# A change to a kernel

A Trainium2 kernel in raw Bass. Each change is traced through the code before it is run; then its result is given, and at the end why.

## The inputs

From the reference program:

~~~python
kernel_name = 'mk_hybrid_d2_jaxref_r8_5c1448'
~~~

The reference program's inputs, by name, type and shape:

~~~text
L0_attn_a_hidden_states: float32 [8, 256, 256]
L0_attn_a_q_a_w: float32 [192, 256]
L0_attn_a_q_a_ln_w: float32 [192]
L0_attn_a_q_b_w: float32 [3072, 192]
L0_attn_a_kv_a_w: float32 [128, 256]
L0_attn_a_kv_a_ln_w: float32 [64]
L0_attn_a_kv_b_w: float32 [4096, 64]
L0_attn_a_o_w: float32 [256, 2048]
L0_attn_b_Wq: float32 [256, 2048]
L0_attn_b_Wk: float32 [256, 2048]
L0_attn_b_Wv: float32 [256, 2048]
L0_attn_b_Wa: float32 [256, 16]
L0_attn_b_ba: float32 [16]
L0_attn_b_Wb: float32 [256, 16]
L0_attn_b_bb: float32 [16]
L0_attn_b_Wg: float32 [256, 2048]
L0_attn_b_Wo: float32 [2048, 256]
L0_attn_b_conv_q_w: float32 [2048, 1, 4]
L0_attn_b_conv_q_b: float32 [2048]
L0_attn_b_conv_k_w: float32 [2048, 1, 4]
L0_attn_b_conv_k_b: float32 [2048]
L0_attn_b_conv_v_w: float32 [2048, 1, 4]
L0_attn_b_conv_v_b: float32 [2048]
L0_attn_b_ln_w: float32 [128]
L0_attn_b_ln_b: float32 [128]
L0_ffn_weight: float32 [256, 256]
L0_ffn_bias: float32 [256]
L1_attn_a_Wq_a: float32 [256, 192]
L1_attn_a_q_norm_w: float32 [192]
L1_attn_a_Wq_b: float32 [192, 3072]
L1_attn_a_Wk_rope: float32 [256, 64]
L1_attn_a_Wkv_a: float32 [256, 64]
L1_attn_a_kv_norm_w: float32 [64]
L1_attn_a_Wkv_b: float32 [64, 4096]
L1_attn_a_Wo: float32 [2048, 256]
L1_attn_b_Wq: float32 [256, 256]
L1_attn_b_bq: float32 [256]
L1_attn_b_Wk: float32 [256, 256]
L1_attn_b_bk: float32 [256]
L1_attn_b_Wv: float32 [256, 256]
L1_attn_b_bv: float32 [256]
L1_attn_b_Wo: float32 [256, 256]
L1_attn_b_bo: float32 [256]
L1_ffn_ln1_w: float32 [256]
L1_ffn_ln2_w: float32 [256]
L1_ffn_Wq: float32 [256, 256]
L1_ffn_Wk: float32 [256, 256]
L1_ffn_Wv: float32 [256, 256]
L1_ffn_Wo: float32 [256, 256]
L1_ffn_A: float32 [256, 16]
L1_ffn_B: float32 [16, 1024]
L1_ffn_W_in_base: float32 [1024, 256]
L1_ffn_W_up_base: float32 [1024, 256]
L1_ffn_W_down: float32 [256, 1024]
~~~

## The kernel

This version passes the check below. Parts that the changes do not touch are left out, as marked.

~~~python
import concourse.bass as bass
from concourse import mybir
from collections import namedtuple
from contextlib import ExitStack
F32 = mybir.dt.float32
BF16 = mybir.dt.bfloat16
ALU = mybir.AluOpType
ACT = mybir.ActivationFunctionType
AX = mybir.AxisListType
P = 128
NB = 8
T = 256
NT = T // P
D = 256
KC = D // P
H = 16
# ... lines 17 to 20 left out
        self.sem = ctx.enter_context(nc.semaphore(name))
        self.per, self.base = per, 0
# ... lines 23 to 28 left out
class Core:
    def __init__(self, ctx, nc, ins):
        def sb(name, shape, dt=F32):
            return ctx.enter_context(nc.sbuf_tensor(name, shape, dt))
# ... lines 33 to 44 left out
        self.xn = sb("xn", [P, NT, D])
        self.xnT = sb("xnT", [P, KC, T])
        self.banks = ctx.enter_context(nc.psum_tensor("bank", [P, 8, 512], F32))
        self.bank = [self.banks[:, i] for i in range(8)]
# ... lines 49 to 58 left out
        self.ln_rstd = sig("ln_rstd", 1)
        self.ln_out = sig("ln_out", NT)
        self.xnT_in_psum = sig("xnT_in_psum", 1)
        self.xnT_ready = sig("xnT_ready", 1)
        self.x_updated = sig("x_updated", 1)
    def ln_ran(self, batches):
        for s in (self.ln_stats, self.ln_mv, self.ln_var, self.ln_rstd, self.ln_out,
                  self.xnT_in_psum, self.xnT_ready):
            s.ran(batches)
        self.x_updated.ran(NB)
class Overlay:
    def __init__(self, nc):
        self.nc = nc
        self.base = self.next = -(-nc.sbuf_base // 32) * 32
    def __call__(self, name, shape, dt=F32):
        columns = 1
        for extent in shape[1:]:
            columns *= extent
        tensor = self.nc.alloc_sbuf_tensor_at(name, shape, dt, offset=self.next)
        self.next += -(-columns * mybir.dt.size(dt) // 32) * 32
        return tensor
class Weights:
    def __init__(self, core, ctx, name, prefix):
        self.core, self.ctx, self.name, self.prefix = core, ctx, name, prefix
# ... lines 83 to 93 left out
    def wait(self, eng):
        eng.wait_ge(self.loaded, 16 * len(self.jobs))
def load_inputs(core):
    nc, ins = core.nc, core.ins
    with nc.Block() as block:
        @block.sync
        def _(sp):
            sp.dma_start(core.x[:, 0], ins["x"][0]).then_inc(core.ready, 16)
            sp.dma_start(core.ident[:], ins["ident"][:]).then_inc(core.ready, 16)
            sp.dma_start(core.mask[:], ins["mask"][:]).then_inc(core.ready, 16)
        @block.vector
        def _(dve):
            for s in (core.ln_stats, core.ln_mv, core.ln_var, core.ln_out):
                s.prime(dve, 1)
            core.x_updated.prime(dve, 2)
            dve.wait_ge(core.ready, 16 * 3)
            nc.vector.tensor_copy(core.ident_bf[:], core.ident[:])
        @block.gpsimd
        def _(pool):
            core.ln_rstd.prime(pool, 1)
            nc.gpsimd.memset(core.minus_half[:], -0.5)
            nc.gpsimd.memset(core.ones_row[:], 1.0)
        @block.scalar
        def _(act):
            core.xnT_ready.prime(act, 1)
        @block.tensor
        def _(pe):
            core.xnT_in_psum.prime(pe, 1)
def ln_stats_dve(core, dve, it, b):
    nc = core.nc
    for t in range(NT):
        nc.vector.bn_stats(core.stats[:, t], core.x[:, b, t]).then_inc(core.ln_stats.sem, 1)
    dve.wait_ge(*core.ln_stats(it, NT))
    nc.vector.memset(core.carrier[:], 0.0)
    for t in range(NT):
        nc.vector.bn_aggr(core.mean_var[:, t], core.stats[:, t]).then_inc(core.ln_mv.sem, 1)
    dve.wait_ge(*core.ln_mv(it, NT))
    nc.vector.tensor_scalar(core.var_eps[:], core.mean_var[:, :, 1], 1e-5, None,
                            ALU.add).then_inc(core.ln_var.sem, 1)
def ln_normalize_dve(core, dve, it, b):
    nc = core.nc
    dve.wait_ge(*core.ln_rstd(it, 1))
    dve.wait_ge(*core.xnT_in_psum(it, 0))
    for t in range(NT):
        nc.vector.tensor_scalar(core.xn[:, t], core.x[:, b, t], core.mean_var[:, t, 0:1],
                                core.rstd[:, t:t + 1], ALU.subtract,
                                ALU.mult).then_inc(core.ln_out.sem, 1)
def ln_rstd_pool(core, pool, it):
    pool.wait_ge(*core.ln_var(it, 1))
    pool.wait_ge(*core.ln_out(it, 0))
    core.nc.gpsimd.tensor_tensor(core.rstd[:], core.var_eps[:], core.minus_half[:, 0:NT],
                                 ALU.pow).then_inc(core.ln_rstd.sem, 1)
# ... lines 146 to 149 left out
def transpose_tokens_pe(core, bank, src, ready, it):
    out = bank[:, :].rearrange("p (c t) -> p c t", c=KC)
    for t in range(NT):
        for c in range(KC):
            last = core.nc.tensor.transpose(out[:, c, t * P:(t + 1) * P], src[:, t, c * P:(c + 1) * P],
                                            core.ident[:])
    return last
QL = 192
QL1 = QL - P
CL = 64
R = 64
LAT = QL + CL + 2 * R
PAIRS = H // 2
# ... lines 163 to 177 left out
        self.latT_ready = sig("latT_ready", 2)
# ... lines 179 to 194 left out
        sem = lambda name: ctx.enter_context(nc.semaphore(name))
# ... lines 196 to 208 left out
def prime_signals(core, prepared, looped):
    with core.nc.Block() as block:
        @block.gpsimd
        def _(pool):
            for s in prepared:
                s.prime(pool, 1)
            for s in looped:
                s.prime(pool, 2)
SCORE_COLS = 3 * P
AHEAD = 4
class Ternary:
    def __init__(self, ctx, core):
        nc = core.nc
        sem = lambda name: ctx.enter_context(nc.semaphore(name))
# ... lines 223 to 226 left out
        self.added = sem("t_added")
        self.w_rows = nc.dram_tensor("t_w_ste_rows", (P, KC, D), F32).ap()
WEIGHT_STEPS = 8
DELTA_AT = 2 * NB - 3
Opening = namedtuple("Opening", [
# ... lines 232 to 237 stand in the diff
    after_attention = call == 0
    done = call * NB
    staged = 4 * (call + 1)
# ... lines 241 to 248 left out
    with ExitStack() as ctx:
        def sb(name, shape, dt=F32):
            return ctx.enter_context(nc.sbuf_tensor(f"{tag}{name}", shape, dt))
# ... lines 252 to 271 left out
        if after_attention:
            w = sb("t_w", [P, KC, D])
# ... lines 274 to 280 stand in the diff
        w_out = sb("w_out", [P, PAIRS, D])
        z, up, down, wt = (w_out[:, 2 * n:2 * n + 2] for n in range(4))
# ... lines 283 to 286 left out
        probs = area[:, 0:AHEAD * SCORE_COLS].rearrange("p (a k) -> p a k", a=AHEAD)
        probsT = area[:, AHEAD * SCORE_COLS:AHEAD * SCORE_COLS + 8 * P].rearrange(
            "p (j k) -> p j k", j=2)
        oT = area[:, H * QL - 2 * T:H * QL].rearrange("p (j t) -> p j t", j=2)
# ... lines 291 to 294 left out
        values = sb("values", [P, 2, NT, CL])
# ... lines 296 to 300 left out
        nmax = sb("nmax", [P, AHEAD, NT])
        sums = sb("sums", [P, 2, 2, NT])
        recip = sb("recip", [P, 2, 2, NT])
# ... lines 304 to 323 left out
        def mla_stats_dve(dve, b):
# ... lines 325 to 327 left out
            else:
                dve.wait_ge(tern.added, done + b + 1)
            ln_stats_dve(core, dve, mla_at(b), b)
        def ternary_stats_dve(dve, b):
            if after_attention:
                dve.wait_ge(*core.x_updated(b, 1))
            ln_stats_dve(core, dve, ternary_at(b), b)
        def ternary_bias_pool(pool, b):
            pool.wait_ge(*core.ln_out(ternary_at(b), NT))
            pool.wait_ge(tern.loaded, 32 * (call + 1))
            nc.gpsimd.tensor_tensor(core.x[:, b], core.x[:, b],
                                    t_bias[:].broadcast_to([P, NT, D]), ALU.add)\
                .then_inc(tern.bias_added, 1)
# ... lines 341 to 348 left out
        def ternary_transposes_pe(pe, b):
            pe.wait_ge(*core.ln_out(ternary_at(b), NT))
# ... lines 351 to 356 left out
            elif after_attention or b > 0:
                pe.wait_ge(*g.latT_ready(latent_before(b), 2))
            transpose_tokens_pe(core, ternary_bank(b), core.xn, None, b)\
                .then_inc(core.xnT_in_psum.sem, 1)
        def ternary_copy_act(act, b):
            act.wait_ge(*core.xnT_in_psum(ternary_at(b), 1))
            if after_attention and b >= NB - 2:
                act.wait_ge(tern.y_in_psum, done + b)
            elif after_attention or b > 0:
                act.wait_ge(*g.lat_in_psum(latent_before(b), NT))
            nc.scalar.copy(ternary_xnT(b)[:].rearrange("p c t -> p (c t)"), ternary_bank(b)[:, :])\
                .then_inc(core.xnT_ready.sem, 1)
        def ternary_y_pe(pe, b):
            pe.wait_ge(*core.xnT_ready(ternary_at(b), 1))
            if after_attention:
                pe.wait_ge(tern.weight_step, WEIGHT_STEPS)
            else:
                pe.wait_ge(tern.loaded, 32 * (call + 1))
# ... lines 375 to 379 left out
            last.then_inc(tern.y_in_psum, 1)
        def ternary_add_dve(dve, b):
            dve.wait_ge(tern.y_in_psum, done + b + 1)
            dve.wait_ge(tern.bias_added, done + b + 1)
            xb = core.x[:, b].rearrange("p t d -> p (t d)")
            nc.vector.tensor_tensor(xb, xb, ternary_bank(b)[:, :], ALU.add)\
                .then_inc(tern.added, 1)
        def ternary_sum_pe(pe):
            pe.wait_ge(tern.ones_set, 1)
            pe.wait_ge(tern.row_sum_ready, 1)
            pe.wait_ge(*g.latT_ready(-1, 2))
            nc.tensor.matmul(b_prep[:, 0:1], ones[:], row_sum[:], start=True, stop=True)\
                .then_inc(tern.sum_in_psum, 1)
        def ternary_row_sum_dve(dve):
            dve.wait_ge(tern.loaded, 32)
            nc.vector.tensor_reduce(row_sum[:], w[:], AX.XY, ALU.add, apply_absolute_value=True)\
                .then_inc(tern.row_sum_ready, 1)
        def ternary_weight_dve(dve):
            step = tern.weight_step
            dve.wait_ge(tern.sum_in_psum, 1)
# ... lines 400 to 571 left out
        def project_pe(pe, n):
            it, p = n // PAIRS, n % PAIRS
            if p == 0:
                pe.wait_ge(*g.latT_ready(it - 1, 2))
# ... lines 576 to 653 left out
        def transposed_act(act, n, j):
# ... lines 655 to 658 left out
            nc.scalar.copy(probsT[:, j, lo:hi], b_pT[j][:, lo:hi]).then_inc(g.probsT_ready.sem, 1)
        def recip_dve(dve, n):
            dve.wait_ge(*g.probs_ready(0, 2 * n + 2))
            dve.wait_ge(*g.recip_spread(0, n - 1))
            nc.vector.reciprocal(recip[:, n % 2], sums[:, n % 2]).then_inc(g.recip_ready.sem, 1)
# ... lines 664 to 693 left out
        def project_out_pe(pe, n):
            it, p = n // PAIRS, n % PAIRS
            pe.wait_ge(*g.oT_ready(0, n + 1))
            if p == 0:
                pe.wait_ge(*core.x_updated(it, 0))
# ... lines 699 to 703 left out
        def residual_dve(dve, it):
            dve.wait_ge(*g.y_done(it, PAIRS))
            xb = core.x[:, it].rearrange("p t d -> p (t d)")
            nc.vector.tensor_tensor(xb, xb, b_y[:, :], ALU.add).then_inc(core.x_updated.sem, 1)
# ... lines 708 to 710 left out
        with nc.Block() as block:
            @block.sync
            def _(sp):
# ... lines 714 to 717 left out
                sp.dma_start(t_bias[:], ins["f0_b"].rearrange("(o n) d -> o n d", o=1)
                             .broadcast_to([P, 1, D])).then_inc(tern.loaded, 16)
                if after_attention:
                    sp.dma_start(w[:], ins["f0_w"][:]).then_inc(tern.loaded, 16)
                else:
                    sp.dma_start(w_ste[:], tern.w_rows).then_inc(tern.loaded, 16)
# ... lines 724 to 727 left out
                if after_attention:
                    for b in range(1, NB):
                        sp.dma_start(core.x[:, b], ins["x"][b]).then_inc(core.others_in, 16)
                for w_ in following:
                    w_.issue(sp)
                if after_attention:
                    sp.wait_ge(tern.weight_step, WEIGHT_STEPS)
                    sp.dma_start(tern.w_rows, w_ste[:]).then_inc(tern.w_stored, 16)
                    sp.wait_ge(tern.w_stored, 16)
                    opening.gates_sp(sp, 0)
                    opening.alpha_sp(sp, 0)
            @block.tensor
            def _(pe):
# ... lines 741 to 755 left out
                project_pe(pe, 0)
                project_pe(pe, 1)
# ... lines 758 to 763 stand in the diff
                    if n + 2 < PAIRS_ALL:
                        project_pe(pe, n + 2)
# ... lines 766 to 776 left out
                    if ternary_in(it) is not None:
                        if p == 6:
# ... lines 779 to 784 stand in the diff
                        opening.xnT_pe(pe, 0, 0)
                    if n <= PAIRS_ALL:
# ... lines 787 to 792 left out
                if after_attention:
                    pe.wait_ge(tern.added, NB - 1)
# ... lines 795 to 799 left out
            def _(dve):
# ... lines 801 to 819 left out
                rope_dve(dve, 0)
                rope_dve(dve, 1)
# ... lines 822 to 827 stand in the diff
                    if last_slot == 1:
                        ln_normalize_dve(core, dve, DELTA_AT, 0)
                    if it + 1 < NB and p == 1:
                        ln_normalize_dve(core, dve, mla_at(it + 1), it + 1)
# ... lines 832 to 850 left out
                    if ternary_in(it) is not None:
                        if p == 5:
# ... lines 853 to 858 stand in the diff
                    if last_slot == 2:
                        opening.set_up_dve(dve)
                    if 3 <= last_slot < PAIRS:
                        opening.taps_dve(dve, 0, last_slot - 3)
# ... lines 863 to 876 left out
            def _(act):
# ... lines 878 to 885 left out
                abs_act(act, 0)
                abs_act(act, 1)
# ... lines 888 to 893 stand in the diff
                    if n + 2 < PAIRS_ALL:
                        abs_act(act, n + 2)
                    if it + 1 < NB:
# ... lines 897 to 899 left out
                            prep_lat_act(act, it, [p - 2])
                        if p == 5:
# ... lines 902 to 907 stand in the diff
                        opening.xnT_act(act, 0, 0)
                    if last_slot == PAIRS:
                        opening.ab_act(act, 0)
                        opening.sigmoid_act(act, 0, 0)
# ... lines 912 to 927 left out
            def _(pool):
# ... lines 929 to 931 left out
                if after_attention:
                    nc.gpsimd.memset(ones[:], 1.0).then_inc(tern.ones_set, 1)
# ... lines 934 to 936 left out
                ln_rstd_pool(core, pool, mla_at(0))
                prep_latent_pool(pool, -1)
                if not after_attention:
                    ln_rstd_pool(core, pool, ternary_at(1))
# ... lines 941 to 946 stand in the diff
                    it, p = n // PAIRS, n % PAIRS
                    pool.wait_ge(*g.q_rope_ready(0, min(n + 2, PAIRS_ALL)))
# ... lines 949 to 951 left out
                    if n + 2 < PAIRS_ALL:
                        rope_pool(pool, n + 2)
# ... lines 954 to 959 stand in the diff
                        opening.set_up_pool(pool)
                    if ternary_in(it) is not None:
                        if p == 5:
                            ln_rstd_pool(core, pool, ternary_at(ternary_in(it)))
                        if p == 6:
                            ternary_bias_pool(pool, ternary_in(it))
                    spread_pool(pool, n)
                    pool.wait_ge(*g.recip_spread(0, n + 1))
                if after_attention:
                    opening.silu(pool, 0, 2)
                    opening.silu(pool, 0, 3)
# ... lines 971 to 977 stand in the diff
        g.probsT_ready.base += 2
GH = 4
# ... lines 980 to 993 left out
        sem = lambda name: ctx.enter_context(core.nc.semaphore(name))
# ... lines 995 to 1035 left out
def delta_sublayer(core, mla, tern, w):
    nc, ins = core.nc, core.ins
    with ExitStack() as ctx:
# ... lines 1039 to 1044 left out
        lay = Overlay(nc)
# ... lines 1046 to 1068 left out
        def set_up_pool(pool):
            pool.wait_ge(*mla.v_ready(NB - 2, 1))
            nc.gpsimd.memset(zeros[:], 0.0)
            nc.gpsimd.memset(decay[0][:, :, 0:1], 0.0).then_inc(g.set_up, 1)
# ... lines 1073 to 1079 left out
        def xnT_pe(pe, b, rounds):
            pe.wait_ge(*core.ln_out(ln_at(b), NT))
            need(pe, g.proj_out, rounds)
            transpose_tokens_pe(core, b_proj, core.xn, core.ln_out, ln_at(b))\
                .then_inc(core.xnT_in_psum.sem, 1)
        def xnT_act(act, b, rounds):
            act.wait_ge(*core.xnT_in_psum(ln_at(b), 1))
            need(act, g.proj_in_psum, rounds)
            need(act, g.ab_in_psum, b)
            nc.scalar.copy(core.xnT[:].rearrange("p c t -> p (c t)"), b_proj[:, :])\
                .then_inc(core.xnT_ready.sem, 1)
        def ab_pe(pe, b):
            bank = b_qk if b > 0 else b_proj
            if b == 0:
                w.wait(pe)
            pe.wait_ge(*core.xnT_ready(ln_at(b), 1))
# ... lines 1096 to 1112 left out
        def ab_act(act, b):
            if b == 0:
                w.wait(act)
# ... lines 1116 to 1207 left out
        def silu(eng, G, r):
# ... lines 1209 to 1290 left out
        opening = Opening(
# ... lines 1292 to 1295 left out
        def sb(name, shape, dt=F32):
            return ctx.enter_context(nc.sbuf_tensor(f"d_{name}", shape, dt))
        sb("opened", [P, (lay.next - lay.base) // 4])
# ... lines 1299 to 1314 left out
        o_n, oT, og = (sb(n, [P, GH, P]) for n in ("o_n", "oT", "og"))
        def v_pe(pe, u):
            G, h0, c, buf, tok = where(u)
            pe.wait_ge(g.qkv_ready, G * CONV + 6)
            need(pe, g.pT_ready, u)
            if u % CHUNKS == CHUNKS - 2 and u + 2 < UNITS:
                pe.wait_ge(g.ab_ready, u // CHUNKS + 2)
            elif u == 0:
                pe.wait_ge(g.ab_ready, 1)
            for j in range(GH):
                last = nc.tensor.transpose(b_qk[:, j * P:(j + 1) * P], vT[buf][:, j, tok],
                                           core.ident[:])
            last.then_inc(g.v_in_psum, 1)
# ... lines 1328 to 1332 left out
        def qk_pe(pe, u):
            G, h0, c, buf, tok = where(u)
            pe.wait_ge(g.qkv_ready, G * CONV + 4)
            pe.wait_ge(g.v_ready, u + 1)
            for j in range(GH):
                last = nc.tensor.matmul(b_qk[:, j * P:(j + 1) * P], kT[buf][:, j, tok],
                                        qT[buf][:, j, tok], start=True, stop=True)
            last.then_inc(g.qk_in_psum, 1)
# ... lines 1341 to 1589 left out
        with nc.Block() as block:
            @block.sync
            def _(sp):
                for u in range(UNITS - 1):
                    alpha_sp(sp, u + 1)
                    if u % CHUNKS == CHUNKS - 2 and u + 2 < UNITS:
                        gates_sp(sp, u // CHUNKS + 1)
            @block.tensor
            def _(pe):
# ... lines 1599 to 1650 left out
            def _(dve):
# ... lines 1652 to 1695 left out
            def _(act):
# ... lines 1697 to 1748 left out
            def _(pool):
                nc.gpsimd.memset(decay[1][:, :, 0:1], 0.0).then_inc(g.set_up, 1)
                pool.wait_ge(g.set_up, 2)
                nc.gpsimd.memset(tT[half(1), :, :, half(0)], 0.0).then_inc(g.set_up, 1)
                pool.wait_ge(g.set_up, 3)
                for u in range(UNITS + 1):
                    e, n, G = u - 1, u % CHUNKS, u // 2
                    ahead = G + 1 if G + 1 < ALL_GROUPS and u < UNITS else None
                    if u % 2 == 0 and u < UNITS:
                        silu(pool, G, 5)
                    if u % 2 == 1 and ahead is not None:
                        silu(pool, ahead, 2)
                    if e >= 0:
                        o_rstd_pool(pool, e)
                    if u % 2 == 0 and u < UNITS:
                        kq_pool(pool, G)
                    if u % 2 == 1 and ahead is not None:
                        silu(pool, ahead, 3)
                    if e >= 0:
                        og_pool(pool, e)
                    if u % 2 == 1 and ahead is not None:
                        silu(pool, ahead, 4)
                    if n == 3 and u + 5 < UNITS:
                        ln_rstd_pool(core, pool, ln_at(u // CHUNKS + 1))
        core.ln_ran(NB - 1)
HD = D // H
GS = 4
SETS = H // GS
ROUNDS = 2
# ... lines 1778 to 1780 left out
VW = 32
FFN, ROTARY = "F", "R"
ORDER = ([(FFN, b) for b in range(5)] +
# ... lines 1784 to 1786 left out
ITEMS = len(ORDER)
SLOTS = ITEMS * SETS
# ... lines 1789 to 1792 left out
STEPS_DEEP = 4
TOKENS_DEEP = 8
MOD_DEEP = 6
OT_DEEP = 4
def closing_jobs():
    jobs, waiting, credit, s = {}, [], 0.0, 0
    while s <= SLOTS or waiting:
# ... lines 1800 to 1812 left out
JOBS = closing_jobs()
ALL_SLOTS = max(JOBS) + 3
class Small:
    def __init__(self, ctx, core):
        sem = lambda name: ctx.enter_context(core.nc.semaphore(name))
        self.sumsq_ready, self.var2_ready = sem("sumsq_ready"), sem("var2_ready")
        self.rms2_ready, self.r_ready = sem("rms2_ready"), sem("r_ready")
        self.residual_added, self.residual_done = sem("residual_added"), sem("s_residual_done")
        self.v_in_psum, self.v_ready = sem("sv_in_psum"), sem("sv_ready")
        self.qk_in_psum, self.qk_ready = sem("qk_in_psum"), sem("qk_ready")
        self.biased, self.shuffled = sem("qk_biased"), sem("qk_shuffled")
# ... lines 1824 to 1828 left out
        self.pv_in_psum, self.turned = sem("spv_in_psum"), sem("s_turned")
        self.recip_ready, self.scaled = sem("s_recip_ready"), sem("s_scaled")
        self.oT_ready = sem("s_oT_ready")
        self.mod_in_psum, self.tanh_ready, self.modh_ready = (sem("mod_in_psum"), sem("tanh_ready"),
                                                              sem("modh_ready"))
        self.gate_up_in_psum, self.gate_tanh = sem("gate_up_in_psum"), sem("gate_tanh")
# ... lines 1835 to 1841 stand in the diff
    w.v = w.load("wv", [P, KC, D])
    w.o = w.load("wo", [P, KC, D])
    w.own_rows = w.load("own_rows", [P, 2])
    if ffn:
        w.a = w.load("wa", [P, KC, P])
        w.ln1, w.ln2 = w.load("ln1", [P, KC]), w.load("ln2", [P, KC])
        w.w_in, w.w_up = w.load("w_in", [P, KC, FF]), w.load("w_up", [P, KC, FF])
        w.b = w.load("wb", [P, FF])
        w.down = w.load("w_down", [P, FC, D])
        w.oa = ctx.enter_context(core.nc.sbuf_tensor("m_woa", [P, KC, P], F32))
        w.a2 = ctx.enter_context(core.nc.sbuf_tensor("m_wa2", [P, KC, P], F32))
    else:
        w.bias_qk = w.load("bias_qk", [P, 2, ROUNDS])
        w.bias_v = w.load("bias_v", [P, 1, D])
# ... lines 1856 to 1862 stand in the diff
            return ctx.enter_context(nc.sbuf_tensor(f"s_{name}", shape, dt))
        g = Small(ctx, core)
        by_kind = {FFN: wf, ROTARY: wr}
        v = sb("v", [P, 2, NT, H, VW])
# ... lines 1867 to 1884 stand in the diff
        blocks = lambda ap: ap.rearrange("p (a c) -> p a c", c=VW)
        flat = lambda ap: ap.rearrange("p a b -> p (a b)")
        is_ffn = lambda j: 0 <= j < ITEMS and ORDER[j][0] == FFN
        is_rotary = lambda j: 0 <= j < ITEMS and ORDER[j][0] == ROTARY
        steps_until, y_count = {}, 0
        for slot in sorted(JOBS):
# ... lines 1891 to 1894 left out
        def prepare_pe(pe):
            wf.wait(pe)
            for e in range(KC):
                for c in range(KC):
                    last = nc.tensor.matmul(core.bank[0][:, e * P:(e + 1) * P],
# ... lines 1900 to 1947 stand in the diff
        def var2_dve(dve, j):
            n = RANK[j]
            need(dve, g.sumsq_ready, NT * (n + 1))
            need(dve, g.rms2_ready, n)
            nc.vector.tensor_scalar(var2[:], sumsq[:], 1.0 / D, 1e-6, ALU.mult, ALU.add)\
                .then_inc(g.var2_ready, 1)
        def rms2_pool(pool, j):
            n = RANK[j]
            need(pool, g.var2_ready, n + 1)
            need(pool, g.r_ready, NT * n)
            nc.gpsimd.tensor_tensor(rms2[:], var2[:], core.minus_half[:, 0:NT], ALU.pow)\
# ... lines 1959 to 1971 stand in the diff
        def xnT_pe(pe, j):
# ... lines 1973 to 1994 stand in the diff
            last.then_inc(g.v_in_psum, 1)
# ... lines 1996 to 2002 stand in the diff
                last = nc.vector.tensor_tensor(
                    v[:, j % 2, :, :, 0:HD], values, wr.bias_v[:].rearrange(
                        "p o (h c) -> p o h c", h=H).broadcast_to([P, NT, H, HD]), ALU.add)
# ... lines 2006 to 2015 stand in the diff
        def own_rows_act(act, j, r_, query):
            need(act, g.scores_in_psum, SETS * (j - 1))
            for e in range(2):
                last = nc.scalar.mul(qm[:, j % 2, r_, e], query,
                                     by_kind[ORDER[j][0]].own_rows[:, e:e + 1])
# ... lines 2021 to 2028 stand in the diff
            need(act, g.shuffled, m)
            need(act, g.cos_ready, m)
# ... lines 2031 to 2033 left out
            last.then_inc(g.biased, 1)
        def rotate_dve(dve, j, r_):
# ... lines 2036 to 2041 left out
            nc.vector.tensor_tensor(sines[:], sines[:], wr.sin[:], ALU.mult).then_inc(g.sin_ready, 1)
# ... lines 2043 to 2054 left out
        def rotary_query_act(act, j, r_):
            need(act, g.qk_sum, ROUNDS * RANK[j] + r_ + 1)
            own_rows_act(act, j, r_, qk[:, j % 2, r_, 0]).then_inc(g.qk_ready, 1)
        def side_free(pe, j, k):
            if k == 0:
                if is_ffn(j):
                    need(pe, g.qk_ready, ROUNDS * j + 2)
                elif is_rotary(j):
                    need(pe, g.biased, ROUNDS * RANK[j] + 2)
                elif is_ffn(j - 1):
# ... lines 2065 to 2071 stand in the diff
                    need(pe, g.biased, ROUNDS * RANK[j + 1] + 1)
                else:
                    need(pe, g.v_ready, j + 2)
# ... lines 2075 to 2130 left out
        def max_dve(dve, s, members_):
            need(dve, g.scores_in_psum, s + 1)
            need(dve, g.probsT_in_psum, GS * (s - 1))
            for i in members_:
                for t, cols in ((0, slice(0, P)), (1, slice(P, 3 * P))):
                    masked_max_dve(core, probs[:, s % 2, i, cols], heads[:, i, cols], cols,
                                   nmax[:, s % 2, t, i:i + 1]).then_inc(g.max_ready, 1)
# ... lines 2138 to 2152 left out
        def copy_act(act, s):
            need(act, g.pv_in_psum, s)
            for i in (0, 2):
                need(act, g.probsT_in_psum, GS * s + i + 1)
                nc.scalar.copy(probsT[:, i], heads[:, i, 0:SCORE_COLS]).then_inc(g.copied_act, 1)
# ... lines 2158 to 2179 left out
        def turn_dve(dve, s):
            need(dve, g.pv_in_psum, s + 1)
            need(dve, g.scaled, s)
            nc.vector.transpose(turned[:], b_side[:, 0:T]).then_inc(g.turned, 1)
        def oT_dve(dve, s):
# ... lines 2185 to 2191 left out
            nc.vector.tensor_tensor(blocks(scaled[:])[:, :, cols], blocks(turned[:])[:, :, 0:HD],
                                    recip[:].broadcast_to([P, T // VW, HD]), ALU.mult)\
                .then_inc(g.scaled, 1)
            if k % 2 == 1:
# ... lines 2196 to 2200 left out
                nc.vector.transpose(oT[:, j % OT_DEEP, k // 2], scaled[:]).then_inc(g.oT_ready, 1)
# ... lines 2202 to 2218 left out
        def tanh_act(act, j):
# ... lines 2220 to 2222 left out
            nc.scalar.activation(tanh_mod[:], b_side[:, 0:T], ACT.Tanh).then_inc(g.tanh_ready, 1)
# ... lines 2224 to 2292 left out
        def y_pe(pe, s):
            for j, step in steps_at(s):
                down_pe(pe, j, step)
            for j in out_at(s):
# ... lines 2297 to 2307 stand in the diff
                        scores_pe(pe, s)
                    if 0 < s <= SLOTS:
# ... lines 2310 to 2326 left out
                        modulate_pe(pe, i, step)
                    if steps_at(s):
# ... lines 2329 to 2335 stand in the diff
                    if 0 <= s < SLOTS:
                        max_dve(dve, s, range(GS // 2))
                    if 0 < s <= SLOTS:
# ... lines 2339 to 2357 left out
                    if k == 3 and j + 2 < ITEMS:
                        normalize_dve(dve, j + 2)
                    if k == 0 and is_ffn(j + 1):
# ... lines 2361 to 2367 stand in the diff
                    if k == 0 and is_rotary(j):
                        rotate_pool(pool, j, 1)
# ... lines 2370 to 2380 stand in the diff
                        gate_act(act, i, step)
                    if k == 0 and is_ffn(j + 1):
                        squares_act(act, j + 1)
# ... lines 2384 to 2395 left out
                    if 0 <= s < SLOTS:
                        copy_act(act, s)
                    if s < SLOTS and side_late(s):
# ... lines 2399 to 2404 stand in the diff
                        need(sp, g.residual_done, j + 1)
                        sp.dma_start(out[b], core.x[:, b]).then_inc(g.stored, 16)
                sp.wait_ge(g.stored, 16 * NB)
def build(nc, ins, out):
    with ExitStack() as ctx:
        core = Core(ctx, nc, ins)
        mla = Mla(ctx, core)
        ternary = Ternary(ctx, core)
        load_inputs(core)
        prime_signals(core, mla.prep, mla.loop)
        with ExitStack() as weights_ctx:
            w = delta_weights(core, weights_ctx)
            delta_sublayer(core, mla, ternary, w)
# ... lines 2418 to 2425 stand in the diff
    f = {}
    tok = lambda w: np.ascontiguousarray(w)
    swap = np.r_[R // 2:R, 0:R // 2]
# ... lines 2429 to 2435 left out
    def mla(tag, qa, qln, qb, ckv, kpe, kvln, kvb, wo):
# ... lines 2437 to 2516 left out
~~~

## The check

Each version is built for the chip and then run in the instruction-level simulator with its race detector on. The run must end, and the outputs must be finite and agree with the reference within bounds. A version can fail by a data race, a semaphore race, a deadlock, NaN or inf, wrong values, a read of memory that it has not written, or a refusal by the build. The simulator fills memory that was never written with NaN and refuses most reads of bytes that still belong to an earlier tile.

## Change 1, to the kernel above

~~~diff
--- before.py
+++ after.py
@@ -232,6 +232,8 @@
     "overlay_end", "set_up_pool", "set_up_dve", "xnT_pe", "xnT_act", "ab_pe", "ab_raw_act",
     "ab_act", "ab_dve", "gates_sp", "alpha_sp", "project_pe", "evacuate_act", "taps_dve",
     "sigmoid_act", "silu", "decay_dve", "last_dve", "kk_pe", "nT_dve", "n_pe", "n_act"])
+StreamOpening = namedtuple("StreamOpening",
+                           ["overlay_end", "set_up_pool", "pe", "dve", "act", "pool"])
 def mla_sublayer(core, g, tern, call, following, opening):
     nc, ins = core.nc, core.ins
     tag = f"a{call}_"
@@ -274,7 +276,8 @@
             ones, row_sum = sb("t_ones", [P, P]), sb("t_row_sum", [P, 1])
             scale, inv = sb("t_scale", [P, 1]), sb("t_inv", [P, 2])
             delta = sb("t_delta", [P, KC, D])
-            assert opening.overlay_end <= nc.sbuf_base
+        assert opening.overlay_end <= nc.sbuf_base
+        if after_attention:
             t_xnT = sb("t_xnT", [P, KC, T])
         wq0 = sb("wq0", [P, H, P])
         wq1 = sb("wq1", [P, H, P])
@@ -758,6 +761,7 @@
                 for n in range(PAIRS_ALL + 2):
                     it, p = n // PAIRS, n % PAIRS
                     last_slot = n - (NB - 1) * PAIRS if after_attention else -1
+                    stream_slot = n - (NB - 1) * PAIRS if not after_attention else -1
                     if n < PAIRS_ALL:
                         scores_pe(pe, n, 0)
                         scores_pe(pe, n, 1)
@@ -779,6 +783,8 @@
                             ternary_transposes_pe(pe, ternary_in(it))
                         if p == 7:
                             ternary_y_pe(pe, ternary_in(it))
+                    if stream_slot >= 0:
+                        opening.pe(pe, stream_slot)
                     if last_slot == 1:
                         pe.wait_ge(*g.latT_ready(NB - 2, 2))
                         pe.wait_ge(tern.added, NB - 2)
@@ -822,6 +828,7 @@
                 for n in range(PAIRS_ALL + 2):
                     it, p = n // PAIRS, n % PAIRS
                     last_slot = n - (NB - 1) * PAIRS if after_attention else -1
+                    stream_slot = n - (NB - 1) * PAIRS if not after_attention else -1
                     if n < PAIRS_ALL:
                         max_dve(dve, n, 0)
                         max_dve(dve, n, 1)
@@ -853,6 +860,8 @@
                             ternary_stats_dve(dve, ternary_in(it))
                         if p == 7:
                             ternary_add_dve(dve, ternary_in(it))
+                    if stream_slot >= 0:
+                        opening.dve(dve, stream_slot)
                     if last_slot == 0:
                         dve.wait_ge(tern.added, 1)
                         ln_stats_dve(core, dve, DELTA_AT, 0)
@@ -888,6 +897,7 @@
                 for n in range(PAIRS_ALL + 1):
                     it, p = n // PAIRS, n % PAIRS
                     last_slot = n - (NB - 1) * PAIRS if after_attention else -1
+                    stream_slot = n - (NB - 1) * PAIRS if not after_attention else -1
                     if n < PAIRS_ALL:
                         exp_act(act, n, 0)
                         exp_act(act, n, 1)
@@ -902,6 +912,8 @@
                             prep_late_act(act, it)
                     if ternary_in(it) is not None and p == 6:
                         ternary_copy_act(act, ternary_in(it))
+                    if stream_slot >= 0:
+                        opening.act(act, stream_slot)
                     if last_slot == 1:
                         act.wait_ge(*g.lat_in_psum(NB - 2, NT))
                         act.wait_ge(tern.y_in_psum, NB - 2)
@@ -941,6 +953,8 @@
                     ternary_bias_pool(pool, 1)
                 query_weights_pool(pool)
                 pool.wait_ge(*g.rms_ready(-1, 1))
+                if not after_attention:
+                    opening.set_up_pool(pool)
                 rope_pool(pool, 0)
                 rope_pool(pool, 1)
                 for n in range(PAIRS_ALL):
@@ -954,6 +968,8 @@
                         pool.wait_ge(*g.q_rope_ready(0, n + 3))
                     if it + 1 < NB and p == 0:
                         ln_rstd_pool(core, pool, mla_at(it + 1))
+                    if n >= (NB - 1) * PAIRS and not after_attention:
+                        opening.pool(pool, n - (NB - 1) * PAIRS)
                     if n == (NB - 1) * PAIRS and after_attention:
                         ln_rstd_pool(core, pool, DELTA_AT)
                     if n == (NB - 1) * PAIRS + 1 and after_attention:
@@ -971,7 +987,8 @@
                     ln_rstd_pool(core, pool, ternary_at(NB - 1))
                     opening.silu(pool, 0, 4)
                     ternary_bias_pool(pool, NB - 1)
-        core.ln_ran(2 * NB + 1 if after_attention else 2 * NB)
+        if after_attention:
+            core.ln_ran(2 * NB + 1)
         for s in g.prep + g.loop:
             s.ran(NB)
         g.probsT_in_psum.base += 2
@@ -1835,7 +1852,7 @@
         self.silu_ready, self.act_ready = sem("silu_ready"), sem("act_ready")
         self.y_steps, self.prepared, self.values_set = (sem("s_y_steps"), sem("s_prepared"),
                                                         sem("s_values_set"))
-        self.stored = sem("stored")
+        self.stored, self.scaled_weights = sem("stored"), sem("s_scaled_weights")
 def small_weights(core, ctx, ffn):
     w = Weights(core, ctx, "m" if ffn else "b", "m_" if ffn else "b_")
     w.q, w.k = (w.load(n, [P, KC, ROUNDS, P]) for n in ("wq", "wk"))
@@ -1856,7 +1873,7 @@
         w.bias_o = w.load("bias_o", [P, 1, D])
         w.cos, w.sin = (w.load(n, [P, 2, T]) for n in ("cos", "sin"))
     return w
-def small_stream(core, wf, wr, out):
+def small_stream(core, mla, tern, wf, wr, out):
     nc = core.nc
     with ExitStack() as ctx:
         def sb(name, shape, dt=F32):
@@ -1867,18 +1884,9 @@
         sumsq, var2, rms2 = sb("sumsq", [P, NT]), sb("var2", [P, NT]), sb("rms2", [P, NT])
         squares, r = sb("squares", [P, NT, D]), sb("r", [P, NT, D])
         xT = sb("xT", [P, TOKENS_DEEP, KC, T])
-        tanh_mod, modh = sb("tanh_mod", [P, T]), sb("modh", [P, MOD_DEEP, T])
-        gate_t, silu = sb("gate_t", [P, 2, T]), sb("silu", [P, 2, T])
-        hidden = sb("hidden", [P, STEPS_DEEP, T])
-        biased, cosines, sines = (sb(n, [P, 2, T]) for n in ("biased", "cosines", "sines"))
-        qk = sb("qk", [P, 2, ROUNDS, 2, T])
-        qm = sb("qm", [P, 2, ROUNDS, 2, T])
-        nmax = sb("nmax", [P, 2, NT, GS])
-        probs = sb("probs", [P, 2, GS, SCORE_COLS])
-        probsT = sb("probsT", [P, GS, SCORE_COLS])
-        turned, scaled = sb("turned", [P, T]), sb("scaled", [P, T])
-        recip = sb("recip", [P, T // VW, 1])
-        oT = sb("oT", [P, OT_DEEP, KC, T])
+        lay = Overlay(nc)
+        qk = lay("s_qk", [P, 2, ROUNDS, 2, T])
+        qm = lay("s_qm", [P, 2, ROUNDS, 2, T])
         heads, b_side, b_step, b_y = (core.banks[:, 0:GS], core.bank[7],
                                       (core.bank[4], core.bank[5]), core.bank[6])
         members = lambda k: [8 * (k // 2) + 2 * i + k % 2 for i in range(GS)]
@@ -1900,48 +1908,39 @@
                                             wf.o[:, c, e * P:(e + 1) * P], wf.a[:, c],
                                             start=(c == 0), stop=(c == KC - 1))
             last.then_inc(g.prepared, 1)
-        def prepare_dve(dve):
-            wf.wait(dve)
+        def scale_dve(weights, scales):
+            for w in weights:
+                for c in range(KC):
+                    last = nc.vector.tensor_scalar(flat(w[:, c]) if len(w.shape) == 4 else w[:, c],
+                                                   flat(w[:, c]) if len(w.shape) == 4 else w[:, c],
+                                                   scales[:, c:c + 1], None, ALU.mult)
+            last.then_inc(g.scaled_weights, 1)
+        def modulation_weights_dve(dve):
             for c in range(KC):
-                for w in (wf.q, wf.k):
-                    nc.vector.tensor_scalar(flat(w[:, c]), flat(w[:, c]), wf.ln1[:, c:c + 1], None,
-                                            ALU.mult)
-                nc.vector.tensor_scalar(wf.v[:, c], wf.v[:, c], wf.ln1[:, c:c + 1], None, ALU.mult)
-                for w in (wf.w_in, wf.w_up):
-                    nc.vector.tensor_scalar(w[:, c], w[:, c], wf.ln2[:, c:c + 1], None, ALU.mult)
                 nc.vector.tensor_scalar(wf.a2[:, c], wf.a[:, c], wf.ln2[:, c:c + 1], None, ALU.mult)
             dve.wait_ge(g.prepared, 1)
-            nc.vector.tensor_copy(flat(wf.oa[:]), core.bank[0][:, 0:KC * P])
-        with nc.Block() as block:
-            @block.sync
-            def _(sp):
-                wf.wait(sp)
-                wr.wait(sp)
-            @block.tensor
-            def _(pe):
-                prepare_pe(pe)
-            @block.vector
-            def _(dve):
-                prepare_dve(dve)
-            @block.gpsimd
-            def _(pool):
-                nc.gpsimd.memset(v[:], 1.0)
+            nc.vector.tensor_copy(flat(wf.oa[:]), core.bank[0][:, 0:KC * P])\
+                .then_inc(g.scaled_weights, 1)
+        def item_ln(j):
+            return j - 1 + 2 * NB
+        def bank_of(j, r_=0):
+            return core.bank[0] if j == 0 and r_ == 0 else b_side
         def stats_dve(dve, j):
             kind, b = ORDER[j]
             producers = [i for i in range(j) if ORDER[i][1] == b]
             if producers:
                 need(dve, g.residual_done, producers[-1] + 1)
-            ln_stats_dve(core, dve, j - 1, b)
+            ln_stats_dve(core, dve, item_ln(j), b)
         def normalize_dve(dve, j):
             before = sum(kind == FFN for kind, _ in ORDER[:j])
             need(dve, g.r_ready, NT * before)
             need(dve, g.sumsq_ready, NT * before)
             need(dve, g.residual_added, j)
-            ln_normalize_dve(core, dve, j - 1, ORDER[j][1])
+            ln_normalize_dve(core, dve, item_ln(j), ORDER[j][1])
         def squares_act(act, j):
             n = RANK[j]
             for t in range(NT):
-                act.wait_ge(*core.ln_out(j - 1, t + 1))
+                act.wait_ge(*core.ln_out(item_ln(j), t + 1))
                 need(act, g.var2_ready, n)
                 nc.scalar.activation(squares[:, t], core.xn[:, t], ACT.Square,
                                      accum_out=sumsq[:, t:t + 1]).then_inc(g.sumsq_ready, 1)
@@ -1959,13 +1958,13 @@
                 .then_inc(g.rms2_ready, 1)
         def r_dve(dve, j):
             need(dve, g.rms2_ready, RANK[j] + 1)
-            dve.wait_ge(*core.xnT_in_psum(j - 1, 0))
+            dve.wait_ge(*core.xnT_in_psum(item_ln(j), 0))
             for t in range(NT):
                 nc.vector.tensor_scalar(r[:, t], core.xn[:, t], rms2[:, t:t + 1], None, ALU.mult)\
                     .then_inc(g.r_ready, 1)
         def residual_pool(pool, j):
             kind, b = ORDER[j]
-            pool.wait_ge(*core.ln_out(j - 1, NT))
+            pool.wait_ge(*core.ln_out(item_ln(j), NT))
             addend = core.xn[:] if kind == FFN else wr.bias_o[:].broadcast_to([P, NT, D])
             nc.gpsimd.tensor_tensor(core.x[:, b], core.x[:, b], addend, ALU.add)\
                 .then_inc(g.residual_added, 1)
@@ -1973,22 +1972,22 @@
             if is_ffn(j):
                 need(pe, g.r_ready, NT * (RANK[j] + 1))
             else:
-                pe.wait_ge(*core.ln_out(j - 1, NT))
-            transpose_tokens_pe(core, b_side, r if is_ffn(j) else core.xn, None, j)\
+                pe.wait_ge(*core.ln_out(item_ln(j), NT))
+            transpose_tokens_pe(core, bank_of(j), r if is_ffn(j) else core.xn, None, j)\
                 .then_inc(core.xnT_in_psum.sem, 1)
         def xnT_act(act, j):
-            act.wait_ge(*core.xnT_in_psum(j - 1, 1))
+            act.wait_ge(*core.xnT_in_psum(item_ln(j), 1))
             old = j - TOKENS_DEEP
             if is_ffn(old):
                 need(act, g.gate_up_in_psum, HIDDEN_STEPS * (RANK[old] + 1))
             need(act, g.qk_in_psum, ROUNDS * (old + 1))
-            nc.scalar.copy(xT[:, j % TOKENS_DEEP].rearrange("p c t -> p (c t)"), b_side[:, :])\
+            nc.scalar.copy(xT[:, j % TOKENS_DEEP].rearrange("p c t -> p (c t)"), bank_of(j)[:, :])\
                 .then_inc(core.xnT_ready.sem, 1)
         def v_pe(pe, j):
-            pe.wait_ge(*core.xnT_ready(j - 1, 1))
+            pe.wait_ge(*core.xnT_ready(item_ln(j), 1))
             for t in range(NT):
                 for c in range(KC):
-                    last = nc.tensor.matmul(b_side[:, t * D:(t + 1) * D],
+                    last = nc.tensor.matmul(bank_of(j)[:, t * D:(t + 1) * D],
                                             xT[:, j % TOKENS_DEEP, c, t * P:(t + 1) * P],
                                             by_kind[ORDER[j][0]].v[:, c], start=(c == 0),
                                             stop=(c == KC - 1))
@@ -1996,7 +1995,7 @@
         def v_evacuate(eng, j):
             need(eng, g.v_in_psum, j + 1)
             need(eng, g.pv_in_psum, SETS * (j - 1))
-            values = b_side[:, :].rearrange("p (t h c) -> p t h c", t=NT, h=H)
+            values = bank_of(j)[:, :].rearrange("p (t h c) -> p t h c", t=NT, h=H)
             if is_ffn(j):
                 last = nc.scalar.copy(v[:, j % 2, :, :, 0:HD], values)
             else:
@@ -2006,10 +2005,10 @@
             last.then_inc(g.v_ready, 1)
         def qk_pe(pe, j, r_):
             w = by_kind[ORDER[j][0]]
-            pe.wait_ge(*core.xnT_ready(j - 1, 1))
+            pe.wait_ge(*core.xnT_ready(item_ln(j), 1))
             for n, wn in enumerate((w.q, w.k)):
                 for c in range(KC):
-                    last = nc.tensor.matmul(b_side[:, n * T:(n + 1) * T], wn[:, c, r_],
+                    last = nc.tensor.matmul(bank_of(j, r_)[:, n * T:(n + 1) * T], wn[:, c, r_],
                                             xT[:, j % TOKENS_DEEP, c], start=(c == 0),
                                             stop=(c == KC - 1))
             last.then_inc(g.qk_in_psum, 1)
@@ -2021,8 +2020,8 @@
             return last
         def qk_act(act, j, r_):
             need(act, g.qk_in_psum, ROUNDS * j + r_ + 1)
-            own_rows_act(act, j, r_, b_side[:, 0:T])
-            nc.scalar.copy(qk[:, j % 2, r_, 1], b_side[:, T:2 * T]).then_inc(g.qk_ready, 1)
+            own_rows_act(act, j, r_, bank_of(j, r_)[:, 0:T])
+            nc.scalar.copy(qk[:, j % 2, r_, 1], bank_of(j, r_)[:, T:2 * T]).then_inc(g.qk_ready, 1)
         def bias_act(act, j, r_):
             m = ROUNDS * RANK[j] + r_
             need(act, g.qk_in_psum, ROUNDS * j + r_ + 1)
@@ -2065,7 +2064,7 @@
                     need(pe, g.modh_ready, RANK[j - 1] + 1)
             elif j + 1 < ITEMS:
                 if k == 1:
-                    pe.wait_ge(*core.xnT_ready(j, 1))
+                    pe.wait_ge(*core.xnT_ready(item_ln(j + 1), 1))
                 elif k == 2 and is_ffn(j + 1):
                     need(pe, g.qk_ready, ROUNDS * (j + 1) + 1)
                 elif k == 2:
@@ -2297,11 +2296,84 @@
                 out_pe(pe, j)
         def side_late(s):
             return s >= 0 and (not steps_at(s) or (s % SETS == 0 and is_ffn(s // SETS - 1)))
-        FIRST = -SETS - 1
+        def opening_pe(pe, slot):
+            if slot == 1:
+                pe.wait_ge(*mla.latT_ready(NB - 2, 2))
+                pe.wait_ge(tern.added, 2 * NB)
+                prepare_pe(pe)
+            elif slot == 3:
+                pe.wait_ge(g.scaled_weights, 1)
+                xnT_pe(pe, 0)
+            elif slot == 4:
+                pe.wait_ge(g.scaled_weights, 2)
+                pe.wait_ge(*core.xnT_ready(item_ln(0), 1))
+                qk_pe(pe, 0, 0)
+            elif slot == 5:
+                pe.wait_ge(g.qk_ready, 1)
+                v_pe(pe, 0)
+        def opening_dve(dve, slot):
+            if slot == 0:
+                wf.wait(dve)
+                dve.wait_ge(*core.x_updated(0, 1))
+                ln_stats_dve(core, dve, item_ln(0), 0)
+            elif slot == 1:
+                normalize_dve(dve, 0)
+                modulation_weights_dve(dve)
+            elif slot == 2:
+                var2_dve(dve, 0)
+                scale_dve((wf.q, wf.k, wf.v), wf.ln1)
+                r_dve(dve, 0)
+            elif slot == 3:
+                scale_dve((wf.w_in,), wf.ln2)
+            elif slot == 4:
+                scale_dve((wf.w_up,), wf.ln2)
+                stats_dve(dve, 1)
+            elif slot == 5:
+                normalize_dve(dve, 1)
+        def opening_act(act, slot):
+            if slot == 1:
+                squares_act(act, 0)
+            elif slot == 3:
+                xnT_act(act, 0)
+            elif slot == 4:
+                wf.wait(act)
+                qk_act(act, 0, 0)
+            elif slot == 5:
+                v_evacuate(act, 0)
+        def opening_pool(pool, slot):
+            if slot == 0:
+                ln_rstd_pool(core, pool, item_ln(0))
+            elif slot == 1:
+                residual_pool(pool, 0)
+                pool.wait_ge(g.residual_added, 1)
+            elif slot == 2:
+                rms2_pool(pool, 0)
+            elif slot == 4:
+                ln_rstd_pool(core, pool, item_ln(1))
+            elif slot == 5:
+                residual_pool(pool, 1)
+                pool.wait_ge(g.residual_added, 2)
+        def opening_set_up_pool(pool):
+            nc.gpsimd.memset(v[:], 1.0).then_inc(g.values_set, 1)
+            pool.wait_ge(g.values_set, 1)
+        mla_sublayer(core, mla, tern, 1, [wf, wr],
+                     StreamOpening(lay.next, opening_set_up_pool, opening_pe, opening_dve,
+                                   opening_act, opening_pool))
+        sb("opened", [P, (lay.next - lay.base) // 4])
+        tanh_mod, modh = sb("tanh_mod", [P, T]), sb("modh", [P, MOD_DEEP, T])
+        gate_t, silu = sb("gate_t", [P, 2, T]), sb("silu", [P, 2, T])
+        hidden = sb("hidden", [P, STEPS_DEEP, T])
+        biased, cosines, sines = (sb(n, [P, 2, T]) for n in ("biased", "cosines", "sines"))
+        nmax = sb("nmax", [P, 2, NT, GS])
+        probs = sb("probs", [P, 2, GS, SCORE_COLS])
+        probsT = sb("probsT", [P, GS, SCORE_COLS])
+        turned, scaled = sb("turned", [P, T]), sb("scaled", [P, T])
+        recip = sb("recip", [P, T // VW, 1])
+        oT = sb("oT", [P, OT_DEEP, KC, T])
         with nc.Block() as block:
             @block.tensor
             def _(pe):
-                for s in range(FIRST, ALL_SLOTS):
+                for s in range(ALL_SLOTS):
                     j, k = s // SETS, s % SETS
                     mod = k == 0 and s <= SLOTS and is_ffn(j - 1)
                     if 0 <= s < SLOTS:
@@ -2329,7 +2401,7 @@
                         y_pe(pe, s - 1)
             @block.vector
             def _(dve):
-                for s in range(FIRST, ALL_SLOTS):
+                for s in range(ALL_SLOTS):
                     j, k = s // SETS, s % SETS
                     for i, step in modulated_late(s - 1):
                         hidden_dve(dve, i, step)
@@ -2361,7 +2433,7 @@
                         r_dve(dve, j + 1)
             @block.gpsimd
             def _(pool):
-                for s in range(FIRST, SLOTS):
+                for s in range(SLOTS):
                     j, k = s // SETS, s % SETS
                     if k == 0 and is_ffn(j + 1):
                         rms2_pool(pool, j + 1)
@@ -2370,11 +2442,11 @@
                     if k == 2 and is_rotary(j + 1):
                         rotate_pool(pool, j + 1, 0)
                     if k == 3 and j + 2 < ITEMS:
-                        ln_rstd_pool(core, pool, j + 1)
+                        ln_rstd_pool(core, pool, item_ln(j + 2))
                         residual_pool(pool, j + 2)
             @block.scalar
             def _(act):
-                for s in range(FIRST, ALL_SLOTS):
+                for s in range(ALL_SLOTS):
                     j, k = s // SETS, s % SETS
                     mod = k == 0 and s <= SLOTS and is_ffn(j - 1)
                     for i, step in modulated_late(s - 1):
@@ -2399,6 +2471,7 @@
                         side_act(act, j, k)
             @block.sync
             def _(sp):
+                wr.wait(sp)
                 for j in range(ITEMS):
                     b = ORDER[j][1]
                     if not any(ORDER[i][1] == b for i in range(j + 1, ITEMS)):
@@ -2418,8 +2491,7 @@
         with ExitStack() as weights_ctx:
             w_ffn = small_weights(core, weights_ctx, True)
             w_rope = small_weights(core, weights_ctx, False)
-            mla_sublayer(core, mla, ternary, 1, [w_ffn, w_rope], None)
-            small_stream(core, w_ffn, w_rope, out)
+            small_stream(core, mla, ternary, w_ffn, w_rope, out)
 def layout(i):
     import numpy as np
     a = {k: np.asarray(v) for k, v in i.items()}
~~~

### Trace

**Step 1. The hunks in order.**
- `StreamOpening`: a new tuple of six fields.
- The `overlay_end` assert now runs in both calls; `t_xnT` stays conditional.
- PE, DVE, ACT and Pool get `stream_slot` hooks in the last batch of call 1; `opening.set_up_pool` runs before `rope_pool(pool, 0)`.
- `core.ln_ran` is skipped in call 1.
- New semaphore `s_scaled_weights`.
- `small_stream` takes `mla, tern`. `qk` and `qm` become overlay tensors of 8192 B each; the others of that group, `tanh_mod` to `oT`, are allocated after the mla call.
- The preparatory Block is removed: SP `wf.wait`/`wr.wait`, PE `prepare_pe`, DVE `prepare_dve`, Pool memset of `v`.
- `item_ln(j)` replaces `j - 1`; `bank_of` puts item 0's early work in bank 0.
- The `opening_*` functions run part of item 0 and part of item 1 in slots 0 to 5.
- The loops start at 0 instead of `FIRST`; `wr.wait(sp)` moves into the final Block's sync engine; `build` calls only `small_stream`.

**Step 2. Layer-norm counts.** Could `item_ln` miscount? `DELTA_AT = 2 * NB - 3 = 13`, `prep_latent_pool(pool, -1)` and the old item 0 at `-1` show that numbering starts at -1. Call 1 has 2·8 = 16 passes, -1 to 14, so item 0 is 15. `j - 1 + 2 * NB` gives 15 for j=0, 16 for j=1 and 23 for j=8. The old code had the base raised by 16 passes and used `j - 1`, so the thresholds are identical. `x_updated.ran(NB)` is skipped as well, but `x_updated(0, 1)` is evaluated inside call 1, where the old base is correct.

**Step 3. What the dropped trips did.** The old PE loop started at s=-5: j=-2,k=3, then j=-1,k=0..3. Does the opening omit the second query/key round? `side_free` pairs k=1 with `xnT_ready` of item j+1, k=2 with `qk_ready` at `ROUNDS * (j + 1) + 1`, k=3 with `v_ready` at j+2, and k=0 with `ROUNDS * j + 2`. `rotate_pool(pool, j, 1)` at k=0 and `rotate_pool(pool, j + 1, 0)` at k=2 agree. So round 1 of item 0 belongs to s=0, and `bank_of(0, 1)` is `b_side`. Item 1 needs stats, normalize, rstd and residual before s=0; slots 4 and 5 give all four. Its squares, `rms2` and `r` follow at k=0. Nothing is lost.

**Step 4. Bank 0 in the opening.** PE slot 1 waits `latT_ready(NB - 2, 2)` and `tern.added >= 16`, then writes the product. DVE copies it to `oa` after `prepared >= 1` and brings `scaled_weights` to 1. PE slot 3 waits for 1 before the transposes. Slot 4 waits for `xnT_ready` before `qk_pe`; slot 5 waits `qk_ready >= 1` before `v_pe`. `scores_pe` at s=0 follows the end of the mla Block. Each overwrite of item 0's bank has its reader's signal. The mla bank assignments are left out, so bank 0's other users there cannot be listed.

**Step 5. Scaled FFN weights.** `wf.wait(dve)` in slot 0 precedes every scaling. The increments run oa=1, q/k/v=2, w_in=3, w_up=4. `qk_pe` waits for 2. PE's `prepare_pe` has `wf.wait(pe)`; ACT has `wf.wait(act)` before `own_rows`. `flat` is applied to q/k only, since `w[:, c]` of a four-dimensional weight has three dimensions; v, w_in and w_up are taken as two-dimensional. The FFN set is covered engine by engine.

**Step 6. `v`, `r`, `xn`.** Pool fills `v`, increments `values_set` and waits for it; its later `ln_rstd` increment carries the order through DVE `ln_out` to ACT, which writes `v` in slot 5. `normalize_dve(1)` needs `r_ready >= 2`, `sumsq_ready >= 2`, `residual_added >= 1` and item 0's `xnT_in_psum`. These come from slots 2, 1, 1 and 3, before slot 5.

**Step 7. Deadlock.** ACT slot 1 waits for `ln_out` of item 0, which DVE emits at the end of its slot 1. Could DVE's middle part need a later ACT copy of that slot? Those lines (832 to 850, 912 to 927) are left out, so this stays open. Pool slot 1 waiting on `ln_out` ahead of `spread_pool` resembles p=5, where Pool's rstd waits for stats at the end of DVE's slot. PE slots 3 to 5 need only earlier DVE slots and ACT results in order.

**Step 8. Overlay.** `qk` and `qm` take 16384 B from the point where mla's buffers begin. They are first written in slot 4, after PE passed `latT_ready(NB - 2, 2)`. The buffers under them (lines 252 to 271) are left out; the assert only checks that they are long enough.

**Step 9. Rotary weights, the removed waits.** `mla_sublayer` issues both sets: `for w_ in following: w_.issue(sp)`. Its call-1 SP stream prints no wait on `wr.loaded` afterwards. Formerly a Block ran `wf.wait(sp)` and `wr.wait(sp)`, and its end held every engine behind SP. That Block is gone. What replaces the second wait? Only `wr.wait(sp)` inside the final Block, at the head of the sync stream, alongside the consumers.

Does any consumer depend on SP there? SP goes on to `need(sp, g.residual_done, j + 1)`, output DMAs incrementing `g.stored`, and `sp.wait_ge(g.stored, 16 * NB)`. It increments nothing that PE, DVE, ACT or Pool waits for in the printed code.

Among the readers, at the first rotary item after five FFN items: PE `v_pe` reads `by_kind[ROTARY].v` after only `xnT_ready`; `qk_pe` reads `w.q`, `w.k` after the same; DVE `v_evacuate` reads `wr.bias_v` after `v_in_psum`; Pool `residual_pool` reads `wr.bias_o` after `ln_out`; DVE reads `wr.sin`; ACT reads `own_rows`. None of these signals derives from `wr.loaded`. Lateness in time is not an order.

**Step 10. Could something else order them?** The end of the mla Block orders engine instructions. The DMA skill page gives the full completion semaphore as the ordering a kernel author has. The `wf` semaphore does not cover `wr`: each `Weights` waits on its own `loaded` with its own `jobs`, and transfers through one queue are not completion-ordered by that page. Some reader bodies are left out, but the passing code needed no per-engine wait in them, and no changed line adds one.

**Step 11. Forecast.** The counts, the opening's bank 0 chain and the FFN weights hold. Open but unproven are the ACT slot 1 wait and the overlay's tenants. The firm finding is that the rotary weight DMAs are unordered with their reads on PE, DVE, ACT and Pool in the final Block. The data is likely to have landed by then, so values would be right, but the race detector should report the pair. A data race is expected.

Verdict before the run: it fails with a data race (chance of passing: 22 in 100).

### Result

The version failed with a data race.

~~~text
RaceCondition: Single-core race (core 0)
READ(b_bias_o) without proper synchronization with prior op WRITE(b_bias_o) that updates b_weights_in to 128, but this READ only waited on b_weights_in >= 0. The prior op is SDMA packets on HWDGE queue of SP (qSPDynamicHW) engines 0,1,2,3,4,5,6,7,8,9,10,11,12,13,14,15 (#187 on engine 0).
Prior Instruction I-32920 :  SP DMACopy out=[dt.float32@b_bias_o_set:[[256, 128], [1, 256]]] in=[dt.float32@in_b_bias_o_set:[[256, 128], [1, 256]]] queue=qSPDynamicHW mode=Copy oob_is_err=True cce_op=AluOpType.bypass single_packet=False ant_dge_precooked=True  update:S[b_weights_in]+=16
Current Instruction I-49492 :  PL TensorTensor wait:S[ln_out]>=94 out=[dt.float32@x_set:[[4096, 128], [1, 512]]] in=[dt.float32@x_set:[[4096, 128], [1, 512]], dt.float32@b_bias_o_set:[[256, 128], [0, 2], [1, 256]]] op=AluOpType.add  update:S[residual_added]++1
~~~

## Trying a fix

Step 9 found it: Pool I-49492 reads b_bias_o with b_weights_in >= 0, while DMA I-32920 brings it to 128. Only SP executes wr.wait. Each of the four consuming engines needs the full wait before its final loop; these heads precede every printed rotary read.

~~~diff
--- before.py
+++ after.py
@@ -2374,4 +2374,5 @@
             @block.tensor
             def _(pe):
+                wr.wait(pe)
                 for s in range(ALL_SLOTS):
                     j, k = s // SETS, s % SETS
@@ -2402,4 +2403,5 @@
             @block.vector
             def _(dve):
+                wr.wait(dve)
                 for s in range(ALL_SLOTS):
                     j, k = s // SETS, s % SETS
@@ -2434,4 +2436,5 @@
             @block.gpsimd
             def _(pool):
+                wr.wait(pool)
                 for s in range(SLOTS):
                     j, k = s // SETS, s % SETS
@@ -2447,4 +2450,5 @@
             @block.scalar
             def _(act):
+                wr.wait(act)
                 for s in range(ALL_SLOTS):
                     j, k = s // SETS, s % SETS
~~~

The ten rotary loads bring b_weights_in to 160, which every consumer now awaits before its first rotary read. SP issued those loads in the preceding Block, so the waits cannot form a cycle, and no buffer or count changes. The remaining risk is a second fault hidden by this race, in a later rotary or tail item; the opening had already run when the race was reported, so that risk is modest. Chance of passing: 88 in 100.

The patched version passed the check.

The run confirms that with each consuming engine waiting for the full rotary count the race is gone and no second fault shows; the patched version was not run on a chip. The patch cures the fault. It orders more than the fault requires: each engine needs to be ordered behind the loads only before its first rotary read, not before its final loop. What remains of the five FFN items after the opening reads no rotary weight, yet waits for those loads too; the opening itself does not. The old `wr.wait(sp)` stays and orders none of the readers. One SP wait after `w_.issue(sp)`, before that Block ends, would also serve.

## Why change 1 failed

The rule is in the message and in the Trainium skill's DMA page: the full completion semaphore is what orders a DMA before its reader. Before the change the Block's end supplied that order by holding every engine behind SP's two waits. A chip lacks that order too, though a whole attention sublayer separates issue from read, so stale data there is improbable (not run).

The trace in hindsight. Step 9 decided it: it listed the waits lost with the removed Block and named Pool's `residual_pool` among the readers. Step 10 closed the escape through queue order. Recounted: `item_ln(0)` = 15, the overlay 2 · 8192 = 16384 bytes, the old first trip s=-5 at j=-2, k=3. Steps 4, 7 and 8 left doubts on omitted lines: bank 0's other users, the DVE middle part, the buffers under the overlay. The failing run reached a rotary item's residual add, likely item 5's, so no deadlock came earlier in it; the patched version passed with bank 0, the slots of the opening and the overlay unchanged, which clears them in the simulator only.

To carry over. When a Block that holds a DMA-completion wait is removed and the wait moves to the issuing engine's stream in a later Block, check that each engine reading the loaded bytes is ordered behind the completion of the load: by a Block end after that wait, by a signal that derives from it, or by its own wait for the full count before its first read.
